# A change to a kernel

A Trainium2 kernel in raw Bass. Each change is traced through the code before it is run; then its result is given, and at the end why.

## The inputs

From the reference program:

~~~python
kernel_name = 'mk_prb_d1_jaxref_r8_79e585'
~~~

The reference program's inputs, by name, type and shape:

~~~text
L0_attn_X: float32 [2, 1024, 128]
L0_attn_Wq: float32 [16, 128, 128]
L0_attn_bq: float32 [16, 128]
L0_attn_Wk: float32 [16, 128, 128]
L0_attn_bk: float32 [16, 128]
L0_attn_Wv: float32 [16, 128, 64]
L0_attn_bv: float32 [16, 64]
L0_attn_Wo: float32 [1024, 128]
L0_attn_bo: float32 [128]
L0_attn_gamma: float32 [128]
L0_attn_beta: float32 [128]
L0_attn_lam: float32 []
L0_ffn_alpha: float32 []
L0_ffn_w_gate: float32 [128, 8]
L0_ffn_b_gate: float32 [8]
L0_ffn_W1m: float32 [128, 512]
L0_ffn_b1m: float32 [512]
L0_ffn_W2m: float32 [512, 128]
L0_ffn_b2m: float32 [128]
L0_ffn_W1e: float32 [8, 128, 512]
L0_ffn_b1e: float32 [8, 512]
L0_ffn_W2e: float32 [8, 512, 128]
L0_ffn_b2e: float32 [8, 128]
~~~

## The kernel

This version passes the check below. Parts that the changes do not touch are left out, as marked.

~~~python
from contextlib import ExitStack
import concourse.bass as bass
from concourse import mybir
F32 = mybir.dt.float32
F32R = mybir.dt.float32r
U32 = mybir.dt.uint32
ALU = mybir.AluOpType
ACT = mybir.ActivationFunctionType
AX = mybir.AxisListType
P = 128
B, S, E = 2, 1024, 128
H, D = 16, 64
TOK = B * S
NT = TOK // P
TB = S // P
IT = B * H
STEPS = IT * TB
QB = 4
KC = S // P
HID, NEXP, TOPK = 512, 8, 2
HC = HID // P
SETS = 1 + B * TOPK
LAG = 3
BANK = 512
UNITS = B * (1 + TOPK) * HC
SET_STEPS = 3 + 2 * SETS + 4 * B
OUT_LAG = 4
SQRT_AT = 5
BODY = 2 * TB
PROJ_AT = (2, 6)
SPLIT_W_AT = 7
W_COLS = 5 * D
LN_EPS = 1e-5
OUT_SCALE = 0.2
QK_SCALE = 0.125
def build(nc, X, Wq, bq, Wk, bk, Wv, bv, Wo, bo, gamma, beta, lam,
          alpha, w_gate, b_gate, W1m, b1m, W2m, b2m, W1e, b1e, W2e, b2e, out):
    v_scratch = nc.dram_tensor("v_scratch", (NT, P, H * D), F32, kind="Internal").ap()
    gate_scratch = nc.dram_tensor("gate_scratch", (1, B * TOPK), F32, kind="Internal").ap()
    with ExitStack() as ctx:
        def sb(name, cols, dt=F32):
            return ctx.enter_context(nc.sbuf_tensor(name, [P, cols], dt))
        def sem(name):
            return ctx.enter_context(nc.semaphore(name))
        x_all = sb("x_all", NT * E)
        x3 = x_all[:, :].rearrange("p (t e) -> p t e", e=E)
        xT_hi = sb("xT_hi", TOK, F32R)
        xT_lo = sb("xT_lo", TOK, F32R)
# ... lines 49 to 52 left out
        work = sb("work", 4096)
# ... lines 54 to 58 left out
        p_mix = sb("p_mix", 4 * S)
        o_t = sb("o_t", 2 * BANK)
        ident = sb("ident", P)
        w1_raw = sb("w1_raw", SETS * HID)
        w2 = sb("w2", SETS * HC * E)
        wqk_raw = sb("wqk_raw", W_COLS)
        wqk_hi = sb("wqk_hi", W_COLS, F32R)
        wqk_lo = sb("wqk_lo", W_COLS, F32R)
# ... lines 67 to 69 left out
        b1_col = sb("b1_col", SETS * HC)
        b2_bc = sb("b2_bc", SETS * E)
        gb_bc = sb("gb_bc", 3 * E)
        small = sb("small", 256)
        top_idx = sb("top_idx", 8, U32)
        sum_x, mean_x, var_x = (small[:, i * NT:(i + 1) * NT] for i in range(3))
        std_x, rstd_x, tmp_x = (small[:, i * NT:(i + 1) * NT] for i in range(3, 6))
# ... lines 77 to 79 left out
        a_mix = small[:, 103:104]
        a_rest = small[:, 104:105]
        coef = small[:, 105:105 + SETS]
        gates = small[:, 116:120]
# ... lines 84 to 96 left out
        zero, eighth = small[:, 242:243], small[:, 243:244]
# ... lines 98 to 100 left out
        bv_bc = o_t[:, :]
        wv_raw = w1_raw[:, 0:H * D]
        wv_hi, wv_lo = k_hi[:, S:S + H * D], k_lo[:, S:S + H * D]
# ... lines 104 to 108 left out
        w1r3 = w1_raw[:, :].rearrange("p (s n) -> p s n", s=SETS)
        w24 = w2[:, :].rearrange("p (s c e) -> p s c e", s=SETS, c=HC)
        ps = ctx.enter_context(nc.psum_tensor("ps", [P, 8 * BANK], F32))
        slot = [ps[:, i * S:(i + 1) * S] for i in range(3)]
        pt_ps = ps[:, 6 * BANK:7 * BANK]
        o_ps = ps[:, 7 * BANK:8 * BANK]
        x_loaded = [sem(f"x_loaded{b}") for b in range(B)]
        small_loaded, bias_loaded = sem("small_loaded"), sem("bias_loaded")
        wv_loaded, wo_loaded, experts_loaded = sem("wv_loaded"), sem("wo_loaded"), sem("experts_loaded")
        id_ready, ln_step, sqrt_done = sem("id_ready"), sem("ln_step"), sem("sqrt_done")
        xn_ready, xt_ps, xt_hi, xt_lo = sem("xn_ready"), sem("xt_ps"), sem("xt_hi"), sem("xt_lo")
        wv_split, v_mm, v_evac = sem("wv_split"), sem("v_mm"), sem("v_evac")
        v_stored = [sem(f"v_stored{i}") for i in range(TB)]
        route, route_mm, route_act = sem("route"), sem("route_mm"), sem("route_act")
        gates_out, gates_in, set_step = sem("gates_out"), sem("gates_in"), sem("set_step")
        bias_table, bias_ready = sem("bias_table"), sem("bias_ready")
        w_loaded, w_split, proj_mm = sem("w_loaded"), sem("w_split"), sem("proj_mm")
# ... lines 126 to 136 left out
        def after(eng, s, count):
            if not isinstance(count, int) or count > 0:
                eng.wait_ge(s, count)
        def now(g, k, lag=0):
            return not isinstance(g, int) or 0 <= g * BODY + k - lag < STEPS
# ... lines 142 to 153 left out
        TILES = []
        for k in range(BODY):
            TILES += [(k, 0), (k, 1)] + [(k, "proj")] * (k % TB in PROJ_AT)
        SLOT = {tile: n % 3 for n, tile in enumerate(TILES)}
        assert len(TILES) % 3 == 0
        def slot_free(g, tile):
            n = TILES.index(tile) - 3
            g, (k, what) = (g, TILES[n]) if n >= 0 else (g - 1, TILES[n])
            if isinstance(g, int) and (g < 0 or (what == "proj" and not now(g, k, -TB))):
                return None
            if what == "proj":
                return lo_done, 2 * (2 * g + k // TB) + 3 + PROJ_AT.index(k % TB)
            return exp_done, 2 * (g * BODY + k) + what + 1
        block = ctx.enter_context(nc.Block())
        @block.sync
        def _(sp):
            xv = X.rearrange("b (t p) e -> p (b t) e", p=P)
            for b in range(B):
                sp.dma_start(x3[:, b * TB:(b + 1) * TB, :], xv[:, b * TB:(b + 1) * TB, :]).then_inc(x_loaded[b], 16)
            sp.dma_start(wv_raw.rearrange("p (h d) -> p h d", h=H), Wv.rearrange("h e d -> e h d"))\
                .then_inc(wv_loaded, 16)
            sp.dma_start(bv_bc, bv.rearrange("h d -> (h d)").partition_broadcast(P)).then_inc(bias_loaded, 16)
            for i, v in enumerate((gamma, beta, bo)):
                sp.dma_start(gb_bc[:, i * E:(i + 1) * E], v.partition_broadcast(P)).then_inc(bias_loaded, 16)
            for half in range(2):
                sp.dma_start(wo3[half * D:(half + 1) * D, :, :], Wo.rearrange("(h d) e -> d h e", d=D))\
                    .then_inc(wo_loaded, 16)
            def load_set(s_, w1, b1, w2_, b2):
                sp.dma_start(w1r3[:, s_, :], w1).then_inc(experts_loaded, 16)
                sp.dma_start(w24[:, s_, :, :], w2_.rearrange("(c p) e -> p c e", p=P)).then_inc(experts_loaded, 16)
                sp.dma_start(b1_col[:, s_ * HC:(s_ + 1) * HC], b1).then_inc(experts_loaded, 16)
                sp.dma_start(b2_bc[:, s_ * E:(s_ + 1) * E], b2.partition_broadcast(P)).then_inc(experts_loaded, 16)
            sp.wait_ge(wv_split, 2)
            load_set(0, W1m, b1m, W2m, b2m)
            def cross_q(par):
                cols = slice(par * S, (par + 1) * S)
                for part, crossed in ((q_hi, qx_hi), (q_lo, qx_lo)):
                    for half in range(2):
                        sp.dma_start(crossed[half * D:(half + 1) * D, cols].bitcast(F32),
                                     part[(1 - half) * D:(2 - half) * D, cols].bitcast(F32)).then_inc(q_crossed, 16)
            def load_v(b, h, par):
                sp.dma_start(v_h[:, par * KC * D:(par + 1) * KC * D].rearrange("p (c d) -> p c d", d=D),
                             v_scratch.rearrange("(b c) p (h d) -> b h p c d", b=B, d=D)
                             [bass.ds(b, 1), bass.ds(h, 1), :, :, :].rearrange("o u p c d -> (o u p) c d"))\
                    .then_inc(v_loaded[par], 16)
            def load_w(h):
                for col, src, cols in ((0, Wk, P), (P, Wk, D), (P + D, Wq, P)):
                    sp.dma_start(wqk_raw[:, col:col + cols],
                                 src[bass.ds(h, 1), :, 0:cols].rearrange("o e c -> (o e) c")).then_inc(w_loaded, 16)
# ... lines 203 to 213 left out
            for b in range(B):
                for c in range(TOPK):
                    e = sp.value_load(top_idx[b:b + 1, c:c + 1], min_val=0, max_val=NEXP - 1)
                    load_set(1 + TOPK * b + c, W1e[bass.ds(e, 1), :, :].rearrange("o a n -> (o a) n"),
                             b1e[bass.ds(e, 1), :, :].rearrange("o p c -> (o p) c"),
                             W2e[bass.ds(e, 1), :, :].rearrange("o n e -> (o n) e"),
                             b2e[bass.ds(e, 1), :].rearrange("o n -> (o n)"))
            sp.wait_ge(gates_out, 16)
            sp.dma_start(gates, gate_scratch.rearrange("o n -> (o n)").partition_broadcast(P))\
                .then_inc(gates_in, 16)
            for v in v_stored:
                sp.wait_ge(v, 16 * B)
            load_v(0, 0, 0)
            def prepare(b, n, par):
                h, next_h = n - b * H, (n + 2) % H if isinstance(n, int) else n + 2 - b * H
                sp.wait_ge(lo_done, 2 * n + 1)
                cross_q(par)
                after(sp, pv_done, 2 * n - 2)
                load_v(b, h, par)
                if isinstance(n, int) and n + 2 >= IT:
                    return
                sp.wait_ge(w_split, 3 * n + 6)
                load_w(next_h)
# ... lines 237 to 249 left out
        def _(pool):
# ... lines 251 to 254 left out
            pool.dma_start(wg, w_gate).then_inc(small_loaded, 16)
            pool.dma_start(bg_bc, b_gate.partition_broadcast(B)).then_inc(small_loaded, 16)
            pool.dma_start(lam_in, lam.partition_broadcast(P)).then_inc(small_loaded, 16)
            pool.dma_start(al_in, alpha.partition_broadcast(P)).then_inc(small_loaded, 16)
            pool.memset(zero, 0.0).then_inc(id_ready, 1)
            pool.memset(eighth, QK_SCALE).then_inc(id_ready, 1)
            pool.wait_ge(wv_loaded, 16)
            pool.tensor_copy(wv_hi, wv_raw).then_inc(wv_split, 1)
            pool.wait_ge(wv_split, 1)
            pool.tensor_tensor(wv_lo, wv_raw, wv_hi.bitcast(F32), ALU.subtract).then_inc(wv_split, 1)
            def split_w(n):
                pool.wait_ge(w_loaded, 48 * (n + 1))
                pool.tensor_tensor(wqk_raw[:, 3 * D:], wqk_raw[:, 3 * D:], eighth.to_broadcast([P, P]), ALU.mult)\
                    .then_inc(w_split, 1)
                after(pool, proj_mm, 2 * n)
                pool.wait_ge(w_split, 3 * n + 1)
                pool.tensor_tensor(wqk_hi[:, :], wqk_raw[:, :], zero.to_broadcast([P, W_COLS]), ALU.subtract)\
                    .then_inc(w_split, 1)
                pool.wait_ge(w_split, 3 * n + 2)
                pool.tensor_tensor(wqk_lo[:, :], wqk_raw[:, :], wqk_hi[:, :].bitcast(F32), ALU.subtract)\
                    .then_inc(w_split, 1)
            def start_y():
                pool.wait_ge(bias_loaded, 128)
                pool.tensor_copy(y3, gb_bc[:, 2 * E:3 * E].unsqueeze(1).to_broadcast([P, NT, E]))\
                    .then_inc(y_started, 1)
            bias = b2_bc[:, :].rearrange("p (s e) -> p s e", s=SETS)
            def set_weights():
                pool.wait_ge(gates_in, 16)
                pool.tensor_scalar(coef[:, 1:SETS], gates, a_rest, None, ALU.mult).then_inc(set_step, 1)
                pool.tensor_copy(coef[:, 0:1], a_mix).then_inc(set_step, 1)
                pool.wait_ge(set_step, 2)
                pool.tensor_scalar(gb_bc[:, 0:2 * E], gb_bc[:, 0:2 * E], OUT_SCALE, None, ALU.mult)\
                    .then_inc(set_step, 1)
                pool.wait_ge(experts_loaded, 64 * SETS)
                for s_ in range(SETS):
                    pool.tensor_scalar(bias[:, s_, :], bias[:, s_, :], coef[:, s_:s_ + 1], None, ALU.mult)\
                        .then_inc(set_step, 1)
            def add_biases(b):
                done = 3 + SETS + 4 * b
                first = bias[:, 1 + TOPK * b, :]
                for v in (bias[:, 2 + TOPK * b, :], bias[:, 0, :], gb_bc[:, E:2 * E]):
                    pool.wait_ge(set_step, done)
                    pool.tensor_tensor(first, first, v, ALU.add).then_inc(set_step, 1)
                    done += 1
                pool.wait_ge(set_step, done)
                xb = x3[:, b * TB:(b + 1) * TB, :]
                pool.tensor_tensor(xb, xb, first.unsqueeze(1).to_broadcast([P, TB, E]), ALU.add)\
                    .then_inc(set_step, 1)
            def scale_w2(s_):
                part = w2[:, s_ * HC * E:(s_ + 1) * HC * E]
                pool.tensor_scalar(part, part, coef[:, s_:s_ + 1], None, ALU.mult).then_inc(set_step, 1)
            pool.wait_ge(id_ready, 4)
            split_w(0)
            start_y()
            split_w(1)
            def step(g, k):
                n, km = g * BODY + k, (k - 1) % BODY
                if now(g, k, 1):
                    e1 = p_mix[:, km % 4 * S:(km % 4 + 1) * S]
                    e2 = e2_buf[:, km % 4 * S:(km % 4 + 1) * S]
                    pool.wait_ge(recip_done, 2 * n)
                    pool.tensor_scalar(e2, e2, l_inv[:, 2 * km + 1:2 * km + 2], l1_neg[:, km % 4:km % 4 + 1],
                                       ALU.mult, ALU.mult).then_inc(scaled, 1)
                    pool.wait_ge(scaled, n)
                    pool.tensor_tensor(e1, e1, e2, ALU.add).then_inc(mix_done, 1)
                if k % TB == SPLIT_W_AT and now(g, k, -2 * TB):
                    split_w(g * 2 + k // TB + 2)
                if isinstance(g, int) and g == 0:
                    if k == 6:
                        set_weights()
                    if 7 <= k < 7 + B:
                        add_biases(k - 7)
                    if 7 + B <= k < 7 + B + SETS:
                        scale_w2(k - 7 - B)
                s_ = k - TB - 1
                if isinstance(g, int) and g == STEPS // BODY - 1 and 0 <= s_ < SETS:
                    pool.wait_ge(s_ready, 2 * TB * (IT - 1))
                    pool.tensor_tensor(w1_hi[s_], w1r3[:, s_, :], zero.to_broadcast([P, HID]), ALU.subtract)\
                        .then_inc(w1_split, 1)
                    pool.wait_ge(w1_split, 2 * s_ + 1)
                    pool.tensor_tensor(w1_lo[s_], w1r3[:, s_, :], w1_hi[s_].bitcast(F32), ALU.subtract)\
                        .then_inc(w1_split, 1)
# ... lines 337 to 339 left out
        def _(pe):
            pe.wait_ge(id_ready, 2)
            def turn_x(b):
                pe.wait_ge(xn_ready, b + 1)
                for i in range(b * TB, (b + 1) * TB):
                    mm = pe.transpose(ps[:, i * P:(i + 1) * P], p_mix[:, i * E:(i + 1) * E], ident[:, :])
                    if i % 4 == 3:
                        mm.then_inc(xt_ps, 1)
            def proj(n, w, into):
                t0 = n // H * S
                pe.wait_ge(w_split, 3 * n + 3)
                for j, (wt, a) in enumerate(((wqk_hi, xT_hi), (wqk_lo, xT_hi), (wqk_hi, xT_lo))):
                    for half in range(2):
                        col = half * D if w else 3 * D
                        mm = pe.matmul(into[:, half * BANK:(half + 1) * BANK], wt[:, col:col + P],
                                       a[:, bass.ds(t0 + half * BANK, BANK)], start=j == 0, stop=j == 2)
                mm.then_inc(proj_mm, 1)
            turn_x(0)
            pe.wait_ge(xt_lo, 2)
            proj(0, 0, slot[0])
            proj(0, 1, slot[2])
            turn_x(1)
            pe.wait_ge(wv_split, 2)
            for i in range(NT):
                for hv in range(2):
# ... lines 365 to 367 left out
                        pe.wait_ge(lo_done, 2)
                    if u % 8 == 0:
                        pe.wait_ge(xt_lo, i // 4 + 1)
                    if u == 10:
                        pe.wait_ge(route, 2)
                        pe.wait_ge(small_loaded, 64)
                        pe.matmul(ps[0:B, 2 * BANK:2 * BANK + NEXP], mean_tok, wg, start=True, stop=True)\
                            .then_inc(route_mm, 1)
# ... lines 376 to 395 left out
            def turn(g, k, half):
                n = g * BODY + k - LAG
                if half == 0:
                    pe.wait_ge(mix_done, n + 1)
                after(pe, pt_evac, 2 * n + half)
                for c in range(4):
                    col = (k - LAG) % 4 * S + (half * 4 + c) * P
                    mm = pe.transpose(pt_ps[:, c * P:(c + 1) * P], p_mix[:, col:col + P], ident[:, :])
                mm.then_inc(pt_ready, 1)
# ... lines 405 to 418 left out
            def out_proj(g, kb):
                head = (g * 2 + kb // 2 - 1) % H
                pe.wait_ge(o_evac, g * (BODY // QB) + kb - 1)
                for t in range(QB):
                    col = (kb % 2) * BANK + t * P
                    mm = pe.matmul(o_ps[:, t * E:(t + 1) * E], o_t[:, col:col + P],
                                   wo_dup[:, bass.ds(head * E, E)], start=True, stop=True, skip_group_check=True)
                mm.then_inc(y_mm, 1)
            def step(g, k):
                kb, j = divmod(k, QB)
                if now(g, k):
                    if k % TB == 0:
                        pe.wait_ge(lo_done, 2 * (g * 2 + k // TB) + 2)
                        pe.wait_ge(q_crossed, 64 * (g * 2 + k // TB + 1))
                    scores(g, k, 0)
                    scores(g, k, 1)
                if now(g, k, LAG):
                    turn(g, k, 0)
                back = 1 if j == 3 else 2
                if j in (3, 0) and now(g, k - j, back * QB):
                    pv(g, kb - back, 0 if j == 3 else 4)
                    pv(g, kb - back, 2 if j == 3 else 6)
                if j == 1 and now(g, k - j, 2 * QB):
                    out_proj(g, kb)
                if k % TB in PROJ_AT and now(g, k, -TB):
                    free = slot_free(g, (k, "proj"))
                    if free:
                        pe.wait_ge(*free)
                    proj(g * 2 + k // TB + 1, PROJ_AT.index(k % TB), slot[SLOT[k, "proj"]])
                if now(g, k, LAG):
                    turn(g, k, 1)
# ... lines 450 to 461 left out
            def output_mm(u):
                b, i = divmod(u, (1 + TOPK) * HC)
                f, c = divmod(i, HC)
                pe.wait_ge(h_done, u + 1)
                if i == 0:
                    after(pe, f_out, 2 * b)
                for t in range(TB):
                    out_ps = ps[:, 6 * BANK + t * E:6 * BANK + (t + 1) * E]
                    mm = pe.matmul(out_ps, hidden[u % 4][:, t * P:(t + 1) * P],
                                   w24[:, 0 if f == 0 else TOPK * b + f, c, :],
                                   start=i == 0 and t % 4 == 0, stop=i == (1 + TOPK) * HC - 1,
                                   skip_group_check=True)
                mm.then_inc(out_mm, 1)
            def start_hidden(k):
                if k == 1:
                    pe.wait_ge(exp_done, 2 * STEPS)
                    pe.wait_ge(w1_split, 2 * SETS)
                if 1 <= k <= OUT_LAG:
                    hidden_mm(k - 1)
# ... lines 481 to 483 left out
            for u in range(OUT_LAG, UNITS + OUT_LAG):
# ... lines 485 to 488 left out
                if u == OUT_LAG:
                    pe.wait_ge(y_evac, STEPS // QB)
                    pe.wait_ge(set_step, SET_STEPS)
                if u >= OUT_LAG:
                    output_mm(u - OUT_LAG)
        @block.scalar
        def _(act):
            act.dma_start(bq_in, bq).then_inc(bias_loaded, 16)
            act.dma_start(bk_in, bk).then_inc(bias_loaded, 16)
            for half in range(2):
                act.dma_start(bkx_in[half * D:(half + 1) * D, :], bk[(1 - half) * D:(2 - half) * D, :])\
                    .then_inc(bias_loaded, 16)
            for col, src, cols in ((0, Wk, P), (P, Wk, D), (P + D, Wq, P)):
                act.dma_start(wqk_raw[:, col:col + cols], src[0, :, 0:cols]).then_inc(w_loaded, 16)
            def high_x(i):
                act.wait_ge(xt_ps, i + 1)
                act.activation(xT_hi[:, i * BANK:(i + 1) * BANK], ps[:, i * BANK:(i + 1) * BANK], ACT.Copy,
                               accum_out=rowsum[:, i:i + 1]).then_inc(xt_hi, 1)
            for b in range(B):
                act.wait_ge(ln_step, 10 * b + 6)
                act.activation(std_x[:, b * TB:(b + 1) * TB], var_x[:, b * TB:(b + 1) * TB], ACT.Sqrt)\
                    .then_inc(sqrt_done, 1)
                if b == 0:
                    high_x(0)
                    high_x(1)
            act.wait_ge(bias_loaded, 128)
            bias3 = bias_of.rearrange("p (h w) -> p h w", w=3)
            act.mul(bias3[:, :, 0], bq_in, QK_SCALE).then_inc(bias_table, 1)
            act.activation(bias3[:, :, 1], bk_in, ACT.Copy).then_inc(bias_table, 1)
            act.activation(bias3[:, :, 2], bkx_in, ACT.Copy).then_inc(bias_table, 1)
            act.wait_ge(bias_table, 3)
            def next_bias(n, par):
                act.activation(bias_now[par], bias_of[:, bass.ds(n % H * 3, 3)], ACT.Copy).then_inc(bias_ready, 1)
# ... lines 522 to 551 left out
            def evac_pt(g, k, half):
                kb, j = divmod(k - LAG, QB)
                if half == 0 and isinstance(g, int) and g * BODY + k == LAG:
                    for v in v_stored:
                        act.wait_ge(v, 16 * B)
                if half == 0 and j == 0:
                    after(act, pv_done, g * (BODY // QB) + kb - 1)
                act.wait_ge(pt_ready, 2 * (g * BODY + k - LAG) + half + 1)
                act.activation(pt4[:, kb % 2, half * 4:half * 4 + 4, j * P:(j + 1) * P],
                               pt_ps.rearrange("p (c q) -> p c q", c=4), ACT.Copy).then_inc(pt_evac, 1)
            def step(g, k):
                if now(g, k, LAG):
                    evac_pt(g, k, 0)
                if now(g, k):
                    exps(g, k, 0)
                if k % TB in PROJ_AT and now(g, k):
                    exps(g, k, 1)
                if now(g, k, LAG):
                    evac_pt(g, k, 1)
                if k % TB not in PROJ_AT and now(g, k):
                    exps(g, k, 1)
                n, par = g * 2 + k // TB + 1, (k // TB + 1) % 2
                if k % TB == 0 and now(g, k, -TB):
                    next_bias(n, par)
                if k % TB in PROJ_AT and now(g, k, -TB):
                    high_part(n, par, PROJ_AT.index(k % TB), slot[SLOT[k, "proj"]])
# ... lines 578 to 588 left out
            def start_gelu(k):
                if k == 2:
                    act.wait_ge(set_step, SET_STEPS)
                if 2 <= k <= 4:
                    gelu(k - 2)
# ... lines 594 to 596 left out
        @block.vector
        def _(dve):
            xn3 = p_mix[:, 0:2 * S].rearrange("p (t e) -> p t e", e=E)
            sq3 = work[:, 0:S].rearrange("p (t e) -> p t e", e=E)
            def inv_std(t, s, base):
                dve.reciprocal(rstd_x[:, t], std_x[:, t]).then_inc(s, 1)
                dve.wait_ge(s, base + 1)
                dve.tensor_tensor(tmp_x[:, t], rstd_x[:, t], rstd_x[:, t], ALU.mult).then_inc(s, 1)
                dve.wait_ge(s, base + 2)
                dve.scalar_tensor_tensor(out=tmp_x[:, t], in0=tmp_x[:, t], scalar=-0.5, in1=var_x[:, t],
                                         op0=ALU.mult, op1=ALU.mult).then_inc(s, 1)
                dve.wait_ge(s, base + 3)
                dve.scalar_tensor_tensor(out=rstd_x[:, t], in0=tmp_x[:, t], scalar=1.5, in1=rstd_x[:, t],
                                         op0=ALU.add, op1=ALU.mult).then_inc(s, 1)
            def low_x(i):
                dve.wait_ge(xt_hi, i + 1)
                dve.tensor_tensor(xT_lo[:, i * BANK:(i + 1) * BANK], ps[:, i * BANK:(i + 1) * BANK],
                                  xT_hi[:, i * BANK:(i + 1) * BANK].bitcast(F32), ALU.subtract).then_inc(xt_lo, 1)
            for b in range(B):
                t = slice(b * TB, (b + 1) * TB)
                o = 10 * b
                dve.wait_ge(x_loaded[b], 16)
                dve.tensor_reduce(sum_x[:, t], x3[:, t, :], AX.X, ALU.add).then_inc(ln_step, 1)
                dve.wait_ge(ln_step, o + 1)
                dve.tensor_scalar(mean_x[:, t], sum_x[:, t], 1.0 / E, None, ALU.mult).then_inc(ln_step, 1)
                dve.wait_ge(ln_step, o + 2)
                dve.tensor_tensor(xn3[:, t, :], x3[:, t, :],
                                  mean_x[:, t].unsqueeze(2).to_broadcast([P, TB, E]), ALU.subtract)\
                    .then_inc(ln_step, 1)
                dve.wait_ge(ln_step, o + 3)
                dve.tensor_tensor(sq3, xn3[:, t, :], xn3[:, t, :], ALU.mult).then_inc(ln_step, 1)
                dve.wait_ge(ln_step, o + 4)
                dve.tensor_reduce(sum_x[:, t], sq3, AX.X, ALU.add).then_inc(ln_step, 1)
                dve.wait_ge(ln_step, o + 5)
                dve.tensor_scalar(var_x[:, t], sum_x[:, t], 1.0 / E, LN_EPS, ALU.mult, ALU.add)\
                    .then_inc(ln_step, 1)
                if b == 1:
                    low_x(0)
                    low_x(1)
                dve.wait_ge(sqrt_done, b + 1)
                inv_std(t, ln_step, o + 6)
                dve.wait_ge(ln_step, o + 10)
                dve.tensor_tensor(xn3[:, t, :], xn3[:, t, :],
                                  rstd_x[:, t].unsqueeze(2).to_broadcast([P, TB, E]), ALU.mult)\
                    .then_inc(xn_ready, 1)
            def low_part(n, par, w, tile):
                dve.wait_ge(hi_done, 2 * n + 1 + w)
                if w == 0:
                    cols = slice(par * S, (par + 1) * S)
                    dve.scalar_tensor_tensor(out=q_lo[:, cols], in0=tile, scalar=bias_now[par][:, 0:1],
                                             in1=q_hi[:, cols].bitcast(F32), op0=ALU.add, op1=ALU.subtract)\
                        .then_inc(lo_done, 1)
                else:
                    for half in range(2):
                        cols = slice(par * S + half * BANK, par * S + (half + 1) * BANK)
                        lo = dve.scalar_tensor_tensor(out=k_lo[:, cols], in0=tile[:, half * BANK:(half + 1) * BANK],
                                                      scalar=bias_now[par][:, 1 + half:2 + half],
                                                      in1=k_hi[:, cols].bitcast(F32), op0=ALU.add, op1=ALU.subtract)
                    lo.then_inc(lo_done, 1)
            def evac_v(first, end):
                for u in range(first, end):
                    i, hv = divmod(u, 2)
                    bank = 4 + (u + 2) % 4
                    dve.wait_ge(v_mm, u + 1)
                    if hv == 0:
                        after(dve, v_stored[i % TB], 16 * (i // TB))
                    dve.tensor_tensor(v_st[:, i % TB, hv * BANK:(hv + 1) * BANK],
                                      ps[:, bank * BANK:(bank + 1) * BANK],
                                      bv_bc[:, hv * BANK:(hv + 1) * BANK], ALU.add).then_inc(v_evac, 1)
# ... lines 666 to 668 left out
            low_x(3)
            dve.tensor_tensor(mean_tok, rowsum[:, 0:4:2], rowsum[:, 1:4:2], ALU.add).then_inc(route, 1)
            dve.wait_ge(route, 1)
            dve.tensor_scalar(mean_tok, mean_tok, 1.0 / S, None, ALU.mult).then_inc(route, 1)
            dve.wait_ge(bias_loaded, 128)
            evac_v(0, 8)
            dve.wait_ge(route_mm, 1)
            dve.tensor_tensor(logit, ps[0:B, 2 * BANK:2 * BANK + NEXP], bg_bc, ALU.add).then_inc(route, 1)
            dve.wait_ge(route, 3)
            dve.tensor_reduce(lg_max, logit, AX.X, ALU.max, negate=True).then_inc(route, 1)
            dve.tensor_scalar(a_mix, al_in, 0.1, 1.0, ALU.max, ALU.min).then_inc(route, 1)
            evac_v(8, 16)
            dve.wait_ge(route_act, 1)
            dve.reciprocal(lg_sum, lg_sum).then_inc(route, 1)
            dve.wait_ge(route, 6)
            dve.tensor_scalar(prob, prob, lg_sum, None, ALU.mult).then_inc(route, 1)
            dve.wait_ge(route, 7)
            dve.max(top8, prob).then_inc(route, 1)
# ... lines 687 to 690 left out
            dve.reciprocal(lg_sum, lg_sum).then_inc(route, 1)
            dve.wait_ge(route, 11)
            dve.tensor_scalar(gate_w, top8[:, 0:TOPK], lg_sum, None, ALU.mult).then_inc(route, 1)
            dve.tensor_scalar(lam_neg, lam_in, -1.0, None, ALU.mult).then_inc(route, 1)
            dve.tensor_scalar(a_rest, a_mix, -1.0, 1.0, ALU.mult, ALU.add).then_inc(route, 1)
            evac_v(16, 2 * NT)
            def row_max(g, k, s):
                m = (k % 2) * 2 + s
                dve.wait_ge(s_ready, 2 * (g * BODY + k) + s + 1)
                dve.tensor_reduce(neg_max[:, m:m + 1], slot[SLOT[k, s]], AX.X, ALU.max, negate=True)\
                    .then_inc(max_done, 1)
# ... lines 702 to 713 left out
            def step(g, k):
                kb, j = divmod(k, QB)
                m, km = g * BODY + k - 1, (k - 1) % BODY
                l, r, e = (km % 4) * 2, km * 2, km % 4
                if j == 1 and now(g, k - j, 2 * QB):
                    dve.wait_ge(pv_done, g * (BODY // QB) + kb - 1)
                    dve.tensor_copy(o_t[:, (kb % 2) * BANK:(kb % 2 + 1) * BANK], o_ps).then_inc(o_evac, 1)
                if now(g, k):
                    row_max(g, k, 0)
                if now(g, k, 1):
                    dve.wait_ge(exp_done, 2 * m + 2)
                    after(dve, scaled, m - 3)
                    dve.reciprocal(l_inv[:, r:r + 2], l_sum[:, l:l + 2]).then_inc(recip_done, 1)
                    dve.tensor_scalar(l1_neg[:, e:e + 1], l_sum[:, l:l + 1], lam_neg, None, ALU.mult)\
                        .then_inc(recip_done, 1)
                if now(g, k):
                    row_max(g, k, 1)
                if j == 2 and now(g, k - j, 2 * QB):
                    add_y(g, kb)
                p = k - 1
                if p % TB in PROJ_AT and now(g, p, -TB):
                    low_part(g * 2 + p // TB + 1, (p // TB + 1) % 2, PROJ_AT.index(p % TB),
                             slot[SLOT[p, "proj"]])
# ... lines 737 to 740 left out
                def over_tokens(v):
                    return v[:, tiles].unsqueeze(2).to_broadcast([P, TB, E])
# ... lines 743 to 772 left out
            def sum_up(b):
                dve.wait_ge(lny, 17 + 3 * b)
                dve.wait_ge(out_mm, (b + 1) * UNITS // B)
                for quad in range(2):
                    bank = ps[:, (6 + quad) * BANK:(7 + quad) * BANK]
                    part = y_acc[:, (2 * b + quad) * BANK:(2 * b + quad + 1) * BANK]
                    dve.tensor_tensor(part, part, bank, ALU.add).then_inc(f_out, 1)
# ... lines 780 to 786 left out
_INS = ["L0_attn_X", "L0_attn_Wq", "L0_attn_bq", "L0_attn_Wk", "L0_attn_bk", "L0_attn_Wv", "L0_attn_bv",
# ... lines 788 to 790 left out
def kernel(**inputs):
# ... lines 792 to 796 left out
    for name in _INS:
# ... lines 798 to 804 left out
        args.append(nc.dram_tensor(f"in_{name}", a.shape, mybir.dt.from_np(a.dtype), kind="ExternalInput").ap())
    args.append(nc.dram_tensor("out", (B, S, E), F32, kind="ExternalOutput").ap())
# ... lines 807 to 810 left out
~~~

## The check

Each version is built for the chip and then run in the instruction-level simulator with its race detector on. The run must end, and the outputs must be finite and agree with the reference within bounds. A version can fail by a data race, a semaphore race, a deadlock, NaN or inf, wrong values, a read of memory that it has not written, or a refusal by the build. The simulator fills memory that was never written with NaN and refuses most reads of bytes that still belong to an earlier tile.

## Change 1, to the kernel above

~~~diff
--- before.py
+++ after.py
@@ -23,7 +23,10 @@
 LAG = 3
 BANK = 512
 UNITS = B * (1 + TOPK) * HC
-SET_STEPS = 3 + 2 * SETS + 4 * B
+SET_MAIN = 6 + B
+SET_STEPS = SET_MAIN + 1 + 2 * (SETS - 1) + B + 2 * B + (SETS - 1)
+COEF_AT, BIAS_AT, SUM_AT, ADD_AT = 20, (21, 22, 25, 26), (28, 29), (33, 36, 41, 44)
+W2_AT = (49, 50, 52, 53, 57, 58, 60, 61)
 OUT_LAG = 4
 SQRT_AT = 5
 BODY = 2 * TB
@@ -113,8 +116,9 @@
         pt_ps = ps[:, 6 * BANK:7 * BANK]
         o_ps = ps[:, 7 * BANK:8 * BANK]
         x_loaded = [sem(f"x_loaded{b}") for b in range(B)]
-        small_loaded, bias_loaded = sem("small_loaded"), sem("bias_loaded")
+        small_loaded, bias_loaded, rows_loaded = sem("small_loaded"), sem("bias_loaded"), sem("rows_loaded")
         wv_loaded, wo_loaded, experts_loaded = sem("wv_loaded"), sem("wo_loaded"), sem("experts_loaded")
+        main_loaded = sem("main_loaded")
         id_ready, ln_step, sqrt_done = sem("id_ready"), sem("ln_step"), sem("sqrt_done")
         xn_ready, xt_ps, xt_hi, xt_lo = sem("xn_ready"), sem("xt_ps"), sem("xt_hi"), sem("xt_lo")
         wv_split, v_mm, v_evac = sem("wv_split"), sem("v_mm"), sem("v_evac")
@@ -164,27 +168,33 @@
             if what == "proj":
                 return lo_done, 2 * (2 * g + k // TB) + 3 + PROJ_AT.index(k % TB)
             return exp_done, 2 * (g * BODY + k) + what + 1
+        def xt_bank(i):
+            bank = (6, 7, 2, 3)[i]
+            return ps[:, bank * BANK:(bank + 1) * BANK]
         block = ctx.enter_context(nc.Block())
         @block.sync
         def _(sp):
             xv = X.rearrange("b (t p) e -> p (b t) e", p=P)
-            for b in range(B):
-                sp.dma_start(x3[:, b * TB:(b + 1) * TB, :], xv[:, b * TB:(b + 1) * TB, :]).then_inc(x_loaded[b], 16)
+            half_b = TB // 2
+            for part in range(2):
+                t = slice(part * half_b, (part + 1) * half_b)
+                sp.dma_start(x3[:, t, :], xv[:, t, :]).then_inc(x_loaded[0], 16)
+            sp.dma_start(x3[:, TB:NT, :], xv[:, TB:NT, :]).then_inc(x_loaded[1], 16)
             sp.dma_start(wv_raw.rearrange("p (h d) -> p h d", h=H), Wv.rearrange("h e d -> e h d"))\
                 .then_inc(wv_loaded, 16)
-            sp.dma_start(bv_bc, bv.rearrange("h d -> (h d)").partition_broadcast(P)).then_inc(bias_loaded, 16)
+            sp.dma_start(bv_bc, bv.rearrange("h d -> (h d)").partition_broadcast(P)).then_inc(rows_loaded, 16)
             for i, v in enumerate((gamma, beta, bo)):
-                sp.dma_start(gb_bc[:, i * E:(i + 1) * E], v.partition_broadcast(P)).then_inc(bias_loaded, 16)
+                sp.dma_start(gb_bc[:, i * E:(i + 1) * E], v.partition_broadcast(P)).then_inc(rows_loaded, 16)
             for half in range(2):
                 sp.dma_start(wo3[half * D:(half + 1) * D, :, :], Wo.rearrange("(h d) e -> d h e", d=D))\
                     .then_inc(wo_loaded, 16)
-            def load_set(s_, w1, b1, w2_, b2):
-                sp.dma_start(w1r3[:, s_, :], w1).then_inc(experts_loaded, 16)
-                sp.dma_start(w24[:, s_, :, :], w2_.rearrange("(c p) e -> p c e", p=P)).then_inc(experts_loaded, 16)
-                sp.dma_start(b1_col[:, s_ * HC:(s_ + 1) * HC], b1).then_inc(experts_loaded, 16)
-                sp.dma_start(b2_bc[:, s_ * E:(s_ + 1) * E], b2.partition_broadcast(P)).then_inc(experts_loaded, 16)
+            def load_set(s_, w1, b1, w2_, b2, loaded):
+                sp.dma_start(w1r3[:, s_, :], w1).then_inc(loaded, 16)
+                sp.dma_start(w24[:, s_, :, :], w2_.rearrange("(c p) e -> p c e", p=P)).then_inc(loaded, 16)
+                sp.dma_start(b1_col[:, s_ * HC:(s_ + 1) * HC], b1).then_inc(loaded, 16)
+                sp.dma_start(b2_bc[:, s_ * E:(s_ + 1) * E], b2.partition_broadcast(P)).then_inc(loaded, 16)
             sp.wait_ge(wv_split, 2)
-            load_set(0, W1m, b1m, W2m, b2m)
+            load_set(0, W1m, b1m, W2m, b2m, main_loaded)
             def cross_q(par):
                 cols = slice(par * S, (par + 1) * S)
                 for part, crossed in ((q_hi, qx_hi), (q_lo, qx_lo)):
@@ -217,7 +227,7 @@
                     load_set(1 + TOPK * b + c, W1e[bass.ds(e, 1), :, :].rearrange("o a n -> (o a) n"),
                              b1e[bass.ds(e, 1), :, :].rearrange("o p c -> (o p) c"),
                              W2e[bass.ds(e, 1), :, :].rearrange("o n e -> (o n) e"),
-                             b2e[bass.ds(e, 1), :].rearrange("o n -> (o n)"))
+                             b2e[bass.ds(e, 1), :].rearrange("o n -> (o n)"), experts_loaded)
             sp.wait_ge(gates_out, 16)
             sp.dma_start(gates, gate_scratch.rearrange("o n -> (o n)").partition_broadcast(P))\
                 .then_inc(gates_in, 16)
@@ -258,10 +268,6 @@
             pool.dma_start(al_in, alpha.partition_broadcast(P)).then_inc(small_loaded, 16)
             pool.memset(zero, 0.0).then_inc(id_ready, 1)
             pool.memset(eighth, QK_SCALE).then_inc(id_ready, 1)
-            pool.wait_ge(wv_loaded, 16)
-            pool.tensor_copy(wv_hi, wv_raw).then_inc(wv_split, 1)
-            pool.wait_ge(wv_split, 1)
-            pool.tensor_tensor(wv_lo, wv_raw, wv_hi.bitcast(F32), ALU.subtract).then_inc(wv_split, 1)
             def split_w(n):
                 pool.wait_ge(w_loaded, 48 * (n + 1))
                 pool.tensor_tensor(wqk_raw[:, 3 * D:], wqk_raw[:, 3 * D:], eighth.to_broadcast([P, P]), ALU.mult)\
@@ -274,39 +280,69 @@
                 pool.tensor_tensor(wqk_lo[:, :], wqk_raw[:, :], wqk_hi[:, :].bitcast(F32), ALU.subtract)\
                     .then_inc(w_split, 1)
             def start_y():
-                pool.wait_ge(bias_loaded, 128)
+                pool.wait_ge(rows_loaded, 64)
                 pool.tensor_copy(y3, gb_bc[:, 2 * E:3 * E].unsqueeze(1).to_broadcast([P, NT, E]))\
                     .then_inc(y_started, 1)
             bias = b2_bc[:, :].rearrange("p (s e) -> p s e", s=SETS)
-            def set_weights():
-                pool.wait_ge(gates_in, 16)
-                pool.tensor_scalar(coef[:, 1:SETS], gates, a_rest, None, ALU.mult).then_inc(set_step, 1)
+            def set_main():
+                pool.wait_ge(route, 5)
                 pool.tensor_copy(coef[:, 0:1], a_mix).then_inc(set_step, 1)
-                pool.wait_ge(set_step, 2)
                 pool.tensor_scalar(gb_bc[:, 0:2 * E], gb_bc[:, 0:2 * E], OUT_SCALE, None, ALU.mult)\
                     .then_inc(set_step, 1)
-                pool.wait_ge(experts_loaded, 64 * SETS)
-                for s_ in range(SETS):
+                pool.wait_ge(main_loaded, 64)
+                pool.wait_ge(set_step, 1)
+                pool.tensor_scalar(bias[:, 0, :], bias[:, 0, :], coef[:, 0:1], None, ALU.mult).then_inc(set_step, 1)
+                pool.tensor_scalar(w2[:, 0:HC * E], w2[:, 0:HC * E], coef[:, 0:1], None, ALU.mult)\
+                    .then_inc(set_step, 1)
+                pool.wait_ge(set_step, 3)
+                pool.tensor_tensor(bias[:, 0, :], bias[:, 0, :], gb_bc[:, E:2 * E], ALU.add).then_inc(set_step, 1)
+                pool.wait_ge(set_step, 5)
+                pool.wait_ge(xn_ready, 2 * B)
+                for b in range(B):
+                    add_row(bias[:, 0, :], b * TB, (b + 1) * TB)
+                pool.tensor_copy(coef[:, 0:1], a_mix).then_inc(set_step, 1)
+            def add_row(row, t0, t1):
+                xb = x3[:, t0:t1, :]
+                pool.tensor_tensor(xb, xb, row.unsqueeze(1).to_broadcast([P, t1 - t0, E]), ALU.add)\
+                    .then_inc(set_step, 1)
+            def set_expert(n):
+                if n == COEF_AT:
+                    pool.wait_ge(gates_in, 16)
+                    pool.wait_ge(experts_loaded, 64 * (SETS - 1))
+                    pool.wait_ge(route, 14)
+                    pool.tensor_scalar(coef[:, 1:SETS], gates, a_rest, None, ALU.mult).then_inc(set_step, 1)
+                if n in BIAS_AT:
+                    s_ = 1 + BIAS_AT.index(n)
+                    pool.wait_ge(set_step, SET_MAIN + 1)
                     pool.tensor_scalar(bias[:, s_, :], bias[:, s_, :], coef[:, s_:s_ + 1], None, ALU.mult)\
                         .then_inc(set_step, 1)
-            def add_biases(b):
-                done = 3 + SETS + 4 * b
-                first = bias[:, 1 + TOPK * b, :]
-                for v in (bias[:, 2 + TOPK * b, :], bias[:, 0, :], gb_bc[:, E:2 * E]):
-                    pool.wait_ge(set_step, done)
-                    pool.tensor_tensor(first, first, v, ALU.add).then_inc(set_step, 1)
-                    done += 1
-                pool.wait_ge(set_step, done)
-                xb = x3[:, b * TB:(b + 1) * TB, :]
-                pool.tensor_tensor(xb, xb, first.unsqueeze(1).to_broadcast([P, TB, E]), ALU.add)\
-                    .then_inc(set_step, 1)
-            def scale_w2(s_):
-                part = w2[:, s_ * HC * E:(s_ + 1) * HC * E]
-                pool.tensor_scalar(part, part, coef[:, s_:s_ + 1], None, ALU.mult).then_inc(set_step, 1)
+                if n in SUM_AT:
+                    first = 1 + TOPK * SUM_AT.index(n)
+                    pool.wait_ge(set_step, SET_MAIN + SETS)
+                    pool.tensor_tensor(bias[:, first, :], bias[:, first, :], bias[:, first + 1, :], ALU.add)\
+                        .then_inc(set_step, 1)
+                if n in ADD_AT:
+                    part = ADD_AT.index(n)
+                    pool.wait_ge(set_step, SET_MAIN + SETS + B)
+                    add_row(bias[:, 1 + TOPK * (part // 2), :], part * TB // 2, (part + 1) * TB // 2)
+                if n in W2_AT:
+                    part = W2_AT.index(n)
+                    cols = slice((2 + part) * HC * E // 2, (3 + part) * HC * E // 2)
+                    s_ = 1 + part // 2
+                    pool.tensor_scalar(w2[:, cols], w2[:, cols], coef[:, s_:s_ + 1], None, ALU.mult)\
+                        .then_inc(set_step, 1)
             pool.wait_ge(id_ready, 4)
-            split_w(0)
+            pool.wait_ge(w_loaded, 48)
+            pool.tensor_tensor(wqk_raw[:, 3 * D:], wqk_raw[:, 3 * D:], eighth.to_broadcast([P, P]), ALU.mult)\
+                .then_inc(w_split, 1)
+            pool.wait_ge(w_split, 2)
+            pool.tensor_tensor(wqk_lo[:, :], wqk_raw[:, :], wqk_hi[:, :].bitcast(F32), ALU.subtract)\
+                .then_inc(w_split, 1)
+            pool.wait_ge(wv_split, 1)
+            pool.tensor_tensor(wv_lo, wv_raw, wv_hi.bitcast(F32), ALU.subtract).then_inc(wv_split, 1)
             start_y()
             split_w(1)
+            set_main()
             def step(g, k):
                 n, km = g * BODY + k, (k - 1) % BODY
                 if now(g, k, 1):
@@ -319,13 +355,7 @@
                     pool.tensor_tensor(e1, e1, e2, ALU.add).then_inc(mix_done, 1)
                 if k % TB == SPLIT_W_AT and now(g, k, -2 * TB):
                     split_w(g * 2 + k // TB + 2)
-                if isinstance(g, int) and g == 0:
-                    if k == 6:
-                        set_weights()
-                    if 7 <= k < 7 + B:
-                        add_biases(k - 7)
-                    if 7 + B <= k < 7 + B + SETS:
-                        scale_w2(k - 7 - B)
+                set_expert(n)
                 s_ = k - TB - 1
                 if isinstance(g, int) and g == STEPS // BODY - 1 and 0 <= s_ < SETS:
                     pool.wait_ge(s_ready, 2 * TB * (IT - 1))
@@ -340,9 +370,11 @@
         def _(pe):
             pe.wait_ge(id_ready, 2)
             def turn_x(b):
-                pe.wait_ge(xn_ready, b + 1)
                 for i in range(b * TB, (b + 1) * TB):
-                    mm = pe.transpose(ps[:, i * P:(i + 1) * P], p_mix[:, i * E:(i + 1) * E], ident[:, :])
+                    if i % 4 == 0:
+                        pe.wait_ge(xn_ready, i // 4 + 1)
+                    mm = pe.transpose(xt_bank(i // 4)[:, i % 4 * P:(i % 4 + 1) * P], p_mix[:, i * E:(i + 1) * E],
+                                      ident[:, :])
                     if i % 4 == 3:
                         mm.then_inc(xt_ps, 1)
             def proj(n, w, into):
@@ -350,12 +382,13 @@
                 pe.wait_ge(w_split, 3 * n + 3)
                 for j, (wt, a) in enumerate(((wqk_hi, xT_hi), (wqk_lo, xT_hi), (wqk_hi, xT_lo))):
                     for half in range(2):
+                        if isinstance(n, int) and n == 0 and j != 1:
+                            pe.wait_ge((xt_hi, xt_hi, xt_lo)[j], half + 1)
                         col = half * D if w else 3 * D
                         mm = pe.matmul(into[:, half * BANK:(half + 1) * BANK], wt[:, col:col + P],
                                        a[:, bass.ds(t0 + half * BANK, BANK)], start=j == 0, stop=j == 2)
                 mm.then_inc(proj_mm, 1)
             turn_x(0)
-            pe.wait_ge(xt_lo, 2)
             proj(0, 0, slot[0])
             proj(0, 1, slot[2])
             turn_x(1)
@@ -368,7 +401,7 @@
                         pe.wait_ge(lo_done, 2)
                     if u % 8 == 0:
                         pe.wait_ge(xt_lo, i // 4 + 1)
-                    if u == 10:
+                    if u == 14:
                         pe.wait_ge(route, 2)
                         pe.wait_ge(small_loaded, 64)
                         pe.matmul(ps[0:B, 2 * BANK:2 * BANK + NEXP], mean_tok, wg, start=True, stop=True)\
@@ -493,25 +526,30 @@
                     output_mm(u - OUT_LAG)
         @block.scalar
         def _(act):
+            for col, src, cols in ((P + D, Wq, P), (0, Wk, P), (P, Wk, D)):
+                act.dma_start(wqk_raw[:, col:col + cols], src[0, :, 0:cols]).then_inc(w_loaded, 16)
             act.dma_start(bq_in, bq).then_inc(bias_loaded, 16)
             act.dma_start(bk_in, bk).then_inc(bias_loaded, 16)
             for half in range(2):
                 act.dma_start(bkx_in[half * D:(half + 1) * D, :], bk[(1 - half) * D:(2 - half) * D, :])\
                     .then_inc(bias_loaded, 16)
-            for col, src, cols in ((0, Wk, P), (P, Wk, D), (P + D, Wq, P)):
-                act.dma_start(wqk_raw[:, col:col + cols], src[0, :, 0:cols]).then_inc(w_loaded, 16)
+            act.wait_ge(w_split, 1)
+            act.activation(wqk_hi[:, :], wqk_raw[:, :], ACT.Copy).then_inc(w_split, 1)
             def high_x(i):
                 act.wait_ge(xt_ps, i + 1)
-                act.activation(xT_hi[:, i * BANK:(i + 1) * BANK], ps[:, i * BANK:(i + 1) * BANK], ACT.Copy,
+                act.activation(xT_hi[:, i * BANK:(i + 1) * BANK], xt_bank(i), ACT.Copy,
                                accum_out=rowsum[:, i:i + 1]).then_inc(xt_hi, 1)
-            for b in range(B):
-                act.wait_ge(ln_step, 10 * b + 6)
+            def sqrt_var(b):
+                act.wait_ge(ln_step, 7 * b + 3)
                 act.activation(std_x[:, b * TB:(b + 1) * TB], var_x[:, b * TB:(b + 1) * TB], ACT.Sqrt)\
                     .then_inc(sqrt_done, 1)
-                if b == 0:
-                    high_x(0)
-                    high_x(1)
-            act.wait_ge(bias_loaded, 128)
+            sqrt_var(0)
+            high_x(0)
+            high_x(1)
+            act.wait_ge(wv_loaded, 16)
+            act.activation(wv_hi, wv_raw, ACT.Copy).then_inc(wv_split, 1)
+            sqrt_var(1)
+            act.wait_ge(bias_loaded, 64)
             bias3 = bias_of.rearrange("p (h w) -> p h w", w=3)
             act.mul(bias3[:, :, 0], bq_in, QK_SCALE).then_inc(bias_table, 1)
             act.activation(bias3[:, :, 1], bk_in, ACT.Copy).then_inc(bias_table, 1)
@@ -597,7 +635,8 @@
         @block.vector
         def _(dve):
             xn3 = p_mix[:, 0:2 * S].rearrange("p (t e) -> p t e", e=E)
-            sq3 = work[:, 0:S].rearrange("p (t e) -> p t e", e=E)
+            parts = work[:, 0:6 * NT].rearrange("p (t v) -> p t v", v=6)
+            moments = small[:, 0:2 * NT].rearrange("p (t v) -> p t v", v=2)
             def inv_std(t, s, base):
                 dve.reciprocal(rstd_x[:, t], std_x[:, t]).then_inc(s, 1)
                 dve.wait_ge(s, base + 1)
@@ -610,35 +649,42 @@
                                          op0=ALU.add, op1=ALU.mult).then_inc(s, 1)
             def low_x(i):
                 dve.wait_ge(xt_hi, i + 1)
-                dve.tensor_tensor(xT_lo[:, i * BANK:(i + 1) * BANK], ps[:, i * BANK:(i + 1) * BANK],
+                dve.tensor_tensor(xT_lo[:, i * BANK:(i + 1) * BANK], xt_bank(i),
                                   xT_hi[:, i * BANK:(i + 1) * BANK].bitcast(F32), ALU.subtract).then_inc(xt_lo, 1)
-            for b in range(B):
-                t = slice(b * TB, (b + 1) * TB)
-                o = 10 * b
-                dve.wait_ge(x_loaded[b], 16)
-                dve.tensor_reduce(sum_x[:, t], x3[:, t, :], AX.X, ALU.add).then_inc(ln_step, 1)
-                dve.wait_ge(ln_step, o + 1)
-                dve.tensor_scalar(mean_x[:, t], sum_x[:, t], 1.0 / E, None, ALU.mult).then_inc(ln_step, 1)
-                dve.wait_ge(ln_step, o + 2)
-                dve.tensor_tensor(xn3[:, t, :], x3[:, t, :],
-                                  mean_x[:, t].unsqueeze(2).to_broadcast([P, TB, E]), ALU.subtract)\
-                    .then_inc(ln_step, 1)
-                dve.wait_ge(ln_step, o + 3)
-                dve.tensor_tensor(sq3, xn3[:, t, :], xn3[:, t, :], ALU.mult).then_inc(ln_step, 1)
-                dve.wait_ge(ln_step, o + 4)
-                dve.tensor_reduce(sum_x[:, t], sq3, AX.X, ALU.add).then_inc(ln_step, 1)
-                dve.wait_ge(ln_step, o + 5)
-                dve.tensor_scalar(var_x[:, t], sum_x[:, t], 1.0 / E, LN_EPS, ALU.mult, ALU.add)\
-                    .then_inc(ln_step, 1)
-                if b == 1:
-                    low_x(0)
-                    low_x(1)
+            def stats(t0, t1):
+                for t in range(t0, t1):
+                    last = dve.bn_stats(parts[:, t, :], x3[:, t, :])
+                return last
+            def moments_of(b):
+                dve.wait_ge(ln_step, 7 * b + 1)
+                for t in range(b * TB, (b + 1) * TB):
+                    last = dve.bn_aggr(moments[:, t, :], parts[:, t, :])
+                last.then_inc(ln_step, 1)
+                dve.wait_ge(ln_step, 7 * b + 2)
+                dve.tensor_scalar(var_x[:, b * TB:(b + 1) * TB], moments[:, b * TB:(b + 1) * TB, 1],
+                                  LN_EPS, None, ALU.add).then_inc(ln_step, 1)
+            def normalise(b):
                 dve.wait_ge(sqrt_done, b + 1)
-                inv_std(t, ln_step, o + 6)
-                dve.wait_ge(ln_step, o + 10)
-                dve.tensor_tensor(xn3[:, t, :], xn3[:, t, :],
-                                  rstd_x[:, t].unsqueeze(2).to_broadcast([P, TB, E]), ALU.mult)\
-                    .then_inc(xn_ready, 1)
+                inv_std(slice(b * TB, (b + 1) * TB), ln_step, 7 * b + 3)
+                dve.wait_ge(ln_step, 7 * b + 7)
+                for t in range(b * TB, (b + 1) * TB):
+                    norm = dve.tensor_scalar(xn3[:, t, :], x3[:, t, :], moments[:, t, 0:1], rstd_x[:, t:t + 1],
+                                             ALU.subtract, ALU.mult)
+                    if t % 4 == 3:
+                        norm.then_inc(xn_ready, 1)
+            dve.wait_ge(x_loaded[0], 16)
+            stats(0, TB // 2)
+            dve.wait_ge(x_loaded[0], 32)
+            stats(TB // 2, TB).then_inc(ln_step, 1)
+            moments_of(0)
+            normalise(0)
+            dve.wait_ge(x_loaded[1], 16)
+            stats(TB, TB + TB // 2)
+            low_x(0)
+            low_x(1)
+            stats(TB + TB // 2, NT).then_inc(ln_step, 1)
+            moments_of(1)
+            normalise(1)
             def low_part(n, par, w, tile):
                 dve.wait_ge(hi_done, 2 * n + 1 + w)
                 if w == 0:
@@ -670,7 +716,7 @@
             dve.tensor_tensor(mean_tok, rowsum[:, 0:4:2], rowsum[:, 1:4:2], ALU.add).then_inc(route, 1)
             dve.wait_ge(route, 1)
             dve.tensor_scalar(mean_tok, mean_tok, 1.0 / S, None, ALU.mult).then_inc(route, 1)
-            dve.wait_ge(bias_loaded, 128)
+            dve.wait_ge(rows_loaded, 64)
             evac_v(0, 8)
             dve.wait_ge(route_mm, 1)
             dve.tensor_tensor(logit, ps[0:B, 2 * BANK:2 * BANK + NEXP], bg_bc, ALU.add).then_inc(route, 1)
~~~

### Trace

**Step 1. Hunks in order.**
- Constants: `SET_MAIN = 6 + B`, a new `SET_STEPS`, and the `*_AT` schedules.
- Semaphores `rows_loaded` and `main_loaded` are new.
- `xt_bank` maps transposed x to PSUM banks 6, 7, 2, 3.
- sp: batch 0 of x is loaded as two DMAs on `x_loaded[0]`. The row vectors move to `rows_loaded`, and set 0 moves to `main_loaded`.
- pool: `wv_hi` and the first `wqk_hi` leave for scalar. `set_main` and `set_expert(n)` replace `set_weights`, `add_biases` and `scale_w2`.
- PE: `turn_x` waits per four tiles, `proj(0, ...)` waits per half, and the routing matmul moves from `u == 10` to `u == 14`.
- scalar: new DMA order, `wqk_hi`, `wv_hi`, `sqrt_var`.
- vector: `bn_stats`/`bn_aggr` into `parts` and `moments`, then `normalise`. The wait before `evac_v` is now on `rows_loaded`.

**Step 2. Set counts.** B = 2, SETS = 5, so SET_MAIN = 8. `set_main` increments for the coef copy 1, gb 2, bias 3, w2 4, add 5, two rows 7, copy 8. After it come coef 9, four biases 13, two sums 15, four adds 19 and eight w2 halves 27. SET_STEPS = 8 + 1 + 8 + 2 + 4 + 4 = 27. The waits of 9, 13 and 15 agree with these counts.

**Step 3. Is `set_expert(n)` reached with integer n?** Its points run from 20 to 61, that is g = 1 to 3, and the old guard `isinstance(g, int) and g == 0` is gone. The driver of `step` is in left-out lines, so whether those groups are unrolled is not settled here.

**Step 4. x halves.** Two DMAs each do `.then_inc(x_loaded[0], 16)`, and vector does `dve.wait_ge(x_loaded[0], 16)` before `stats(0, TB // 2)`. Nothing makes sp wait between them. The Trainium skill's DMA page says two in-flight DMAs sharing one semaphore can fill the count before the first has landed. The wait of 32 is sound, while the wait of 16 can be met by a mixture. This is a possible semaphore race, depending on how the detector treats DMAs of one queue.

**Step 5. First weight split.** pool's multiply raises `w_split` to 1. Scalar waits for 1, writes `wqk_hi` and raises it to 2. pool waits for 2 and raises it to 3. `split_w(1)` waits for 4 and 5 after its own increment. For `wv`, scalar waits `wv_loaded` 16 and raises `wv_split` to 1, then pool raises it to 2. The handoffs are ordered.

**Step 6. Layer norm.** For b = 0: stats 1, aggr 2, var 3, then `inv_std` 4 to 7, and `normalise` waits for 7. For b = 1 the values are 8, 9, 10 and 11 to 14. `sqrt_var` waits for 3 and 10. `moments` covers `small` columns 0:32 and `var_x` 32:48, so they do not overlap. `xn_ready` ends at 4, and `set_main` waits for 2 * B = 4 before x is changed. `route` 5 is `a_mix`, and 14 is `a_rest`, counting on from `wait_ge(route, 11)`.

**Step 7. PSUM banks of x.** `proj` writes banks 0, 1 and 4, 5, and x uses 6, 7 and then 2, 3. V unit u uses bank 4 + (u + 2) % 4, so u = 0 takes bank 6 and u = 1 bank 7. `proj` at j = 2 already waited for `xt_lo` 2, which frees both. The routing matmul writes bank 2 after `route` 2, which vector issues after `low_x(3)`. That access is ordered.

**Step 8. Can PE reach `u == 14`?** Vector's order is `evac_v(0, 8)`, then `dve.wait_ge(route_mm, 1)`, then logit, `lg_max`, `a_mix`, then `evac_v(8, 16)`. The only `route_mm` increment printed is the routing matmul, now at u = 14.

V units rotate over four banks:
- u = 8 → 4 + 10 % 4 = 6
- u = 9 → 7
- u = 10 → 4
- u = 11 → 5
- u = 12 → 6 again
- u = 13 → 7 again

Before u = 12 writes bank 6, unit 8 must be evacuated, so `v_evac` must be 9. At that point vector has evacuated only units 0 to 7, so `v_evac` is 8, and it stands at the `route_mm` wait.

**Step 9. Old position against new.** At u = 10, PE needed only banks last used by units up to 6 (or 7 for u = 11), and `evac_v(0, 8)` covers these. The routing matmul ran, and vector went on to units 8 to 15. At u = 14, PE must first pass u = 12 and 13, which reuse the banks of units 8 and 9. Those are evacuated only after `route_mm` is raised.

PE's own `v_evac` wait lies in left-out lines. A four-bank rotation needs one before the bank is overwritten, and the passing version had to have it. With it, PE waits for `v_evac` 9 and vector waits for `route_mm` 1, a cycle of two queues. Without it, u = 12 would overwrite unit 8 unread. The diff does not alter `evac_v(0, 8)` or its place, so nothing printed breaks the cycle.

**Step 10. What else stands behind it.** `set_main` waits for `route` 5, which comes after `route_mm`, so pool stalls too. Scalar's routing work and the V stores stop as well. No other engine increments `route_mm` or `v_evac` in the printed code.

**Step 11. Weighing.** The `x_loaded[0]` wait of 16 is earlier in time but depends on DMA completion order and on how strictly it is judged. The cycle of step 8 holds on every schedule: PE at unit 12 needs unit 8 evacuated, vector will not evacuate it before the routing matmul, and PE issues that matmul only at unit 14. The forecast is a hang, with the semaphore race as the second candidate.

Verdict before the run: it deadlocks (chance of passing: 5 in 100).

### Result

The version failed with a semaphore race.

~~~text
SemaphoreRace: DVE (I-4925) waits for semaphore $100 x_loaded0 >= 16, which can be met by SP (I-52) (incremented it to 16) and also by SP (I-53) (incremented it to 32): on hardware the wait may pass after either.
~~~

## Trying a fix

Step 4 found it: sp's two half loads, I-52 and I-53, both raise x_loaded0, so DVE's wait for 16 can pass after either. Each half needs its own semaphore. Steps 8 and 9 likely describe a hidden cycle; units 8 to 11 must be evacuated before the route_mm wait.

~~~diff
--- before.py
+++ after.py
@@ -116,5 +116,5 @@
         pt_ps = ps[:, 6 * BANK:7 * BANK]
         o_ps = ps[:, 7 * BANK:8 * BANK]
-        x_loaded = [sem(f"x_loaded{b}") for b in range(B)]
+        x_loaded = [sem(f"x_loaded{b}") for b in range(B + 1)]
         small_loaded, bias_loaded, rows_loaded = sem("small_loaded"), sem("bias_loaded"), sem("rows_loaded")
         wv_loaded, wo_loaded, experts_loaded = sem("wv_loaded"), sem("wo_loaded"), sem("experts_loaded")
@@ -179,5 +179,5 @@
             for part in range(2):
                 t = slice(part * half_b, (part + 1) * half_b)
-                sp.dma_start(x3[:, t, :], xv[:, t, :]).then_inc(x_loaded[0], 16)
+                sp.dma_start(x3[:, t, :], xv[:, t, :]).then_inc(x_loaded[part * B], 16)
             sp.dma_start(x3[:, TB:NT, :], xv[:, TB:NT, :]).then_inc(x_loaded[1], 16)
             sp.dma_start(wv_raw.rearrange("p (h d) -> p h d", h=H), Wv.rearrange("h e d -> e h d"))\
@@ -675,5 +675,5 @@
             dve.wait_ge(x_loaded[0], 16)
             stats(0, TB // 2)
-            dve.wait_ge(x_loaded[0], 32)
+            dve.wait_ge(x_loaded[B], 16)
             stats(TB // 2, TB).then_inc(ln_step, 1)
             moments_of(0)
@@ -718,5 +718,5 @@
             dve.tensor_scalar(mean_tok, mean_tok, 1.0 / S, None, ALU.mult).then_inc(route, 1)
             dve.wait_ge(rows_loaded, 64)
-            evac_v(0, 8)
+            evac_v(0, 12)
             dve.wait_ge(route_mm, 1)
             dve.tensor_tensor(logit, ps[0:B, 2 * BANK:2 * BANK + NEXP], bg_bc, ALU.add).then_inc(route, 1)
@@ -724,5 +724,5 @@
             dve.tensor_reduce(lg_max, logit, AX.X, ALU.max, negate=True).then_inc(route, 1)
             dve.tensor_scalar(a_mix, al_in, 0.1, 1.0, ALU.max, ALU.min).then_inc(route, 1)
-            evac_v(8, 16)
+            evac_v(12, 16)
             dve.wait_ge(route_act, 1)
             dve.reciprocal(lg_sum, lg_sum).then_inc(route, 1)
~~~

Each x wait now has one DMA that can meet it. Evacuating units 8 to 11 first frees the banks for units 12 to 15, so PE can reach the routing matmul at u == 14; V units 0 to 11 need no routing result in the printed code. One semaphore is added. The main remaining risk is that set_expert's points, n = 20 to 61, fall in a loop that is not unrolled, which would leave set_step short. Chance of passing: 66 in 100.

The patched version passed the check.

The pass confirms that a semaphore per half load cures the race, and that nothing else in the patched version fails the check, `set_expert` included; the patched version was not run on a chip. The evacuation hunk was not tested alone, and its cycle rests on a guess at PE's left-out `v_evac` wait, so it is not proven. The try's "units 8 to 11 must be evacuated" was too broad: units 12 and 13, which precede the routing matmul, take the banks of units 8 and 9, and unit 11's bank is needed only by unit 15, after it. In its own order vector now takes the logit after unit 11 instead of unit 7.

## Why change 1 failed

The deciding rule is from the DMA page of the Trainium skill, and the check enforces it: DMAs in flight together on one semaphore can fill a count between them, so a wait for less than their full sum does not show that any one of them has landed. To wait for one of them alone, give it its own semaphore or order the DMAs. Before the change each `x_loaded[b]` had one DMA, and 16 was its full count.

A chip could be harmed. By that page, engine completions of the second load can lift the count to 16 before every share of the first has landed, and `bn_stats` could then read stale bytes. The page reports such stale reads in one test program on trn2; this kernel was not run on one.

The trace in hindsight. Step 4 quoted the right lines and rule but left the result "possible", depending on "how the detector treats DMAs of one queue", and step 11 ranked it second to the hang. Assumed without checking: that a race must occur on a given schedule to count. That wait precedes the first statistics, long before any V unit.

Steps 8 and 9 rest on a V-bank wait on PE that is left out, so the claim "on every schedule" in step 11 was too strong. The bank count is right: units 12 and 13 reuse the banks of units 8 and 9, while vector had evacuated 0 to 7. A hang is likely, but no run showed it. The patched version rules it out: `evac_v(0, 12)` precedes the `route_mm` wait, so the banks for units 12 to 15 come free.

To carry over. When one DMA is split into several on the same semaphore, check every wait below the full sum: unless something orders the DMAs, it identifies none of them. Such a wait is a failure of this check by itself, and it ranks ahead of a hang that lies later in the program.
